# A change to a kernel

A Trainium2 kernel in Tile for eight cores. Each change is traced through the code before it is run; then its result is given, and at the end why.

## The inputs

From the reference program:

~~~python
kernel_name = 'mk_prb_d1_jaxref_r4_a9d5df'
~~~

The reference program's inputs, by name, type and shape, before any split over the cores:

~~~text
L0_attn_x: bfloat16 [8, 512, 256]
L0_attn_ln1_g: bfloat16 [256]
L0_attn_ln1_b: bfloat16 [256]
L0_attn_ln2_g: bfloat16 [256]
L0_attn_ln2_b: bfloat16 [256]
L0_attn_att_time_mix: bfloat16 [1, 1, 256]
L0_attn_att_combined_mix: bfloat16 [1, 1, 256]
L0_attn_time_decay: bfloat16 [256]
L0_attn_time_first: bfloat16 [256]
L0_attn_Wk: bfloat16 [256, 256]
L0_attn_Wv: bfloat16 [256, 256]
L0_attn_Wr: bfloat16 [256, 256]
L0_attn_Wo: bfloat16 [256, 256]
L0_attn_ffn_time_mix: bfloat16 [1, 1, 256]
L0_attn_ffn_combined_mix: bfloat16 [1, 1, 256]
L0_attn_Fk: bfloat16 [1024, 256]
L0_attn_Fv: bfloat16 [256, 1024]
L0_attn_Fr: bfloat16 [256, 256]
L0_ffn_norm_weight: bfloat16 [256]
L0_ffn_router_weight: bfloat16 [16, 256]
L0_ffn_router_bias: bfloat16 [16]
L0_ffn_fc1_weight: bfloat16 [16, 1024, 256]
L0_ffn_fc1_bias: bfloat16 [16, 1024]
L0_ffn_fc2_weight: bfloat16 [16, 256, 1024]
L0_ffn_fc2_bias: bfloat16 [16, 256]
~~~

## The kernel

This version passes the check below. Parts that the changes do not touch are left out, as marked.

~~~python
import numpy as np
import concourse.bass as bass
from concourse import mybir
BF = mybir.dt.bfloat16
F32 = mybir.dt.float32
I32 = mybir.dt.int32
U32 = mybir.dt.uint32
A = mybir.AluOpType
AF = mybir.ActivationFunctionType
AX = mybir.AxisListType
RG = [list(range(8))]
EPS = 1e-5
ROUNDS = 6
MESH = ("core_a", "core_b", "hbm")
def input_shard_spec():
    return {
        "L0_attn_x": (MESH, None, None),
        "L0_ffn_fc1_weight": (MESH, None, None),
        "L0_ffn_fc1_bias": (MESH, None),
        "L0_ffn_fc2_weight": (MESH, None, None),
        "L0_ffn_fc2_bias": (MESH, None),
    }
def kernel(tc, ins, outs):
    nc = tc.nc
    out = outs[0]
    V, S_, G, T, SY = nc.vector, nc.scalar, nc.gpsimd, nc.tensor, nc.sync
    with tc.sbuf_pool(name="cst", bufs=1) as cp, tc.sbuf_pool(name="wk", bufs=1) as wp, \
            tc.sbuf_pool(name="rot", bufs=2) as rp, tc.psum_pool(name="ps", bufs=2) as pp:
        def ps_tp():
            return pp.tile([128, 1024], BF, name="tp")
        def ps_sm():
            return pp.tile([128, 512], F32, name="sm")
        def ps_tk():
            return pp.tile([128, 512], F32, name="tk")
        def ps_mm():
            return pp.tile([128, 512], F32, name="mm")
        ET = mybir.EngineType
        F16 = mybir.dt.float16
        x = wp.tile([128, 4, 256], BF, name="x")
        SY.dma_start(out=x[:], in_=ins["L0_attn_x"][0].rearrange("(i p) f -> p i f", p=128))
        rw = cp.tile([16, 256], BF, name="rw")
        SY.dma_start(out=rw[:], in_=ins["L0_ffn_router_weight"][:, :])
        nw16 = cp.tile([16, 256], BF, name="nw16")
        SY.dma_start(out=nw16[:], in_=ins["L0_ffn_norm_weight"][:].unsqueeze(0).broadcast_to([16, 256]))
        def load_w(name, nb, cols, src):
            t = wp.tile([128, nb, cols], BF, name=name)
            SY.dma_start(out=t[:], in_=src.rearrange("(b p) f -> p b f", p=128))
            return t
        wk_n = load_w("wk_n", 2, 256, ins["L0_attn_Wk"][:, :])
        wv_n = load_w("wv_n", 2, 256, ins["L0_attn_Wv"][:, :])
        wnat = wp.tile([128, 4, 2048], BF, name="wnat", tag="big16")
        f1_n = [wnat[:, e].rearrange("p (b f) -> p b f", b=8) for e in range(2)]
        f2_n = [wnat[:, 2 + e].rearrange("p (b f) -> p b f", b=2) for e in range(2)]
        def load_f2(e):
            SY.dma_start(out=f2_n[e], in_=ins["L0_ffn_fc2_weight"][e].rearrange("(b p) f -> p b f", p=128))
        load_f2(0)
# ... lines 57 to 59 left out
        NV = len(vnames)
        vrow = cp.tile([NV, 256], BF, name="vrow")
# ... lines 62 to 65 left out
        b1row = cp.tile([16, 128], BF, name="b1row")
# ... lines 67 to 71 left out
        rb = cp.tile([128, 16], BF, name="rb")
# ... lines 73 to 77 left out
        b2row = cp.tile([1, 2, 256], BF, name="b2row")
# ... lines 79 to 81 left out
        idf = cp.tile([128, 128], F32, name="idf")
        V.memset(idf[:], 1.0)
        G.affine_select(idf[:], idf[:], pattern=[[-1, 128]], compare_op=A.is_equal, fill=0.0, base=0, channel_multiplier=1)
        tiny = cp.tile([128, 1], F32, name="tiny")
        V.memset(tiny[:], 1e-37)
        warm = cp.tile([128, 1], F32, name="warm")
        S_.activation(warm[:], tiny[:], AF.Exp)
        mhalf = cp.tile([128, 4], F32, name="mhalf")
        V.memset(mhalf[:], -0.5)
        phalf = cp.tile([16, 1], F32, name="phalf")
        V.memset(phalf[:], 0.5)
        onesb = cp.tile([128, 128], BF, name="onesb")
        V.memset(onesb[:], 1.0)
        onesf = cp.tile([128, 128], F32, name="onesf")
        V.memset(onesf[:], 1.0)
        eb = cp.tile([128, 128], F16, name="eb")
# ... lines 98 to 100 left out
        pidx = cp.tile([128, 1], I32, name="pidx")
        G.iota(pidx[:], pattern=[[0, 1]], base=0, channel_multiplier=1)
        rsel = []
        for h in range(2):
            t = cp.tile([16, 2, 4, 16], F32, name=f"rsel{h}")
# ... lines 106 to 109 left out
        em = cp.tile([128, 2], F32, name="em")
        V.memset(em[:], 1.0)
        G.affine_select(em[:], em[:], pattern=[[-64, 2]], compare_op=A.is_equal, fill=0.0, base=0, channel_multiplier=1)
        tri = cp.tile([128, 128], BF, name="tri")
        G.affine_select(tri[:], onesb[:], pattern=[[1, 128]], compare_op=A.is_ge, fill=0.0, base=0, channel_multiplier=-1)
        isl = rp.tile([128, 64], I32, name="isl", bufs=1)
        G.iota(isl[:], pattern=[[1, 64]], base=1, channel_multiplier=0)
        d0 = cp.tile([128, 64], F32, name="d0")
        V.memset(d0[:], 1.0)
        V.memset(d0[:, 32:33], 0.0)
        idb = cp.tile([128, 128], BF, name="idb")
        V.tensor_copy(idb[:], idf[:])
        jint = cp.tile([128, 1], I32, name="jint")
        V.tensor_scalar(out=jint[:], in0=pidx[:], scalar1=15, scalar2=None, op0=A.bitwise_and)
        gint = cp.tile([128, 1], I32, name="gint")
        V.tensor_scalar(out=gint[:], in0=pidx[:], scalar1=63, scalar2=None, op0=A.bitwise_and)
        jcol = cp.tile([128, 1], F32, name="jcol")
        V.tensor_copy(jcol[:], jint[:])
        gcol = cp.tile([128, 1], F32, name="gcol")
        V.tensor_copy(gcol[:], gint[:])
        bm = cp.tile([128, 1], F32, name="bm")
        V.tensor_scalar(out=bm[:], in0=gcol[:], scalar1=15.5, scalar2=None, op0=A.is_le)
        jp = cp.tile([128, 1], F32, name="jp")
        V.tensor_scalar(out=jp[:], in0=jcol[:], scalar1=0.5, scalar2=None, op0=A.is_ge)
        V.tensor_tensor(out=bm[:], in0=bm[:], in1=jp[:], op=A.mult)
        jt = cp.tile([128, 128], F32, name="jt")
        V.tensor_scalar(out=jt[:], in0=onesf[:], scalar1=jcol[:], scalar2=None, op0=A.mult)
        X1 = wp.tile([128, 2, 514], F32, name="X1")
        Ai = wp.tile([128, 2, 513], F32, name="Ai")
        Bi = wp.tile([128, 2, 513], F32, name="Bi")
        X3 = wp.tile([128, 2, 514], BF, name="X3")
# ... lines 141 to 145 left out
        sl_io = cp.tile([128, 64, 16], BF, name="sl_io")
# ... lines 147 to 151 left out
        xT = wp.tile([128, 2, 512], BF, name="xT")
        S_.copy(xT[:].rearrange("p k t -> p (k t)"), xtp[:])
        st = wp.tile([128, 4, 6], F32, name="st")
        mv = wp.tile([128, 4, 2], F32, name="mv")
# ... lines 156 to 159 left out
        vv = wp.tile([128, 4], F32, name="vv")
        V.tensor_scalar(out=vv[:], in0=mv[:, :, 1], scalar1=1.0 + EPS, scalar2=EPS * EPS, op0=A.mult, op1=A.add)
        s = wp.tile([128, 4], F32, name="s")
        G.tensor_tensor(out=s[:], in0=vv[:], in1=mhalf[:], op=A.pow)
        wp16 = wp.tile([16, 256], F32, name="wp16")
        V.tensor_tensor(out=wp16[:], in0=rw[:], in1=nw16[:], op=A.mult)
# ... lines 166 to 170 left out
        whl = wp.tile([128, 2, 2, 16], BF, name="whl")
        wtv = wtp[:, 0:32].rearrange("p (k e) -> p k e", k=2)
        V.tensor_copy(whl[:, :, 0, :], wtv)
        V.tensor_tensor(out=whl[:, :, 1, :], in0=wtv, in1=whl[:, :, 0, :], op=A.subtract)
        sq = wp.tile([16, 256], F32, name="sq")
        ss = wp.tile([16, 1], F32, name="ss")
        S_.activation(sq[:], wp16[:], AF.Square, accum_out=ss[:])
        bnd = wp.tile([16, 1], F32, name="bnd")
        G.tensor_tensor(out=bnd[:], in0=ss[:], in1=phalf[:], op=A.pow)
        sj = cp.tile([128, 128], F16, name="sj")
        V.scalar_tensor_tensor(out=sj[:], in0=sjp[:, 0:128], scalar=jcol[:], in1=eb[:], op0=A.is_equal, op1=A.mult)
        sjh = cp.tile([128, 128], F16, name="sjh")
        V.tensor_scalar(out=sjh[:], in0=sj[:], scalar1=-0.5, scalar2=None, op0=A.mult)
# ... lines 184 to 191 left out
        L = wp.tile([128, 4, 16], F32, name="L")
        mW = wp.tile([128, 4, 16], F32, name="mW")
        def b4(ap):
            return ap.unsqueeze(2).broadcast_to([128, 4, 16])
        def b16(ap):
            return ap.unsqueeze(1).broadcast_to([128, 4, 16])
        V.tensor_tensor(out=mW[:], in0=b4(mv[:, :, 0]), in1=b16(swp[:, 0:16]), op=A.mult)
        V.tensor_tensor(out=L[:], in0=lgp[:, 0:64].rearrange("p (i e) -> p i e", i=4), in1=mW[:], op=A.subtract)
        V.tensor_tensor(out=L[:], in0=L[:], in1=b4(s[:]), op=A.mult)
        lt = wp.tile([16, 514], F32, name="lt")
        V.tensor_scalar(out=lt[:, 512:513], in0=bnd[:], scalar1=-16.16, scalar2=None, op0=A.mult)
        V.tensor_scalar(out=lt[:, 513:514], in0=bnd[:], scalar1=32.32 / 16.0, scalar2=None, op0=A.mult)
# ... lines 204 to 208 left out
        lr = wp.tile([16, 514], F32, name="lr")
        with tc.collective(replica_groups=RG, shared_outs=[lr[:]], sems=1) as cc:
            (rv,) = cc.sems
            inc = cc.remote_dma_broadcast_einops(lr[:], lt[:], remote_sem=rv, rearrange="R (S e) f -> S (R e) f")
            cc.wait_inc(rv, inc, acquire=[lr[:]])
        vc = cp.tile([128, 48], F32, name="vc")
        def vec(n, k):
            return vc[:, k * 16 + n:k * 16 + n + 1]
        def tr_unit(o, nat, c0, n, blocks, scale=None, eng="a"):
            tp = ps_tp()
            for q, (k, b) in enumerate(blocks[c0:c0 + n]):
                T.transpose(tp[:, q * 128:(q + 1) * 128], nat[:, b, k * 128:(k + 1) * 128], idb[:])
            of = o[:].rearrange("p k c -> p (k c)")[:, c0 * 128:(c0 + n) * 128]
            src = tp[:, 0:n * 128]
            if scale is None:
                (V.tensor_copy if eng == "v" else S_.copy)(of, src)
            elif eng == "v":
                V.tensor_scalar(out=of, in0=src, scalar1=scale, scalar2=None, op0=A.mult)
            else:
                S_.activation(of, src, AF.Copy, scale=scale)
        def tr_units(name, nat, nb, nk, scale=None, eng="aa"):
            o = wp.tile([128, nk, nb * 128], BF, name=name)
            blocks = [(k, b) for k in range(nk) for b in range(nb)]
            us = []
            for n_, c0 in enumerate(range(0, len(blocks), 8)):
                sc = scale(n_) if callable(scale) else scale
                us.append(lambda c0=c0, sc=sc, en=eng[n_ % 2]: tr_unit(o, nat, c0, min(8, len(blocks)), blocks, sc, en))
            return o, us
        wkT, u_wk = tr_units("wkT", wk_n, 2, 2)
        wvT, u_wv = tr_units("wvT", wv_n, 2, 2)
        wrT, u_wr = tr_units("wrT", wr_n, 2, 2)
        woT, u_wo = tr_units("woT", wo_n, 2, 2, scale=0.5)
        fkT, u_fk = tr_units("fkT", fk_n, 8, 2, eng="av")
        frT, u_fr = tr_units("frT", fr_n, 2, 2)
        fvT, u_fv = tr_units("fvT", fv_n, 2, 8, scale=0.5, eng="av")
        f1T, f2T, u_f1, u_f2 = [], [], [], []
        for e in range(2):
            o, u = tr_units(f"f1T{e}", f1_n[e], 8, 2, scale=lambda k: vec(10, k), eng="av")
            f1T.append(o)
            u_f1 += u
            o, u = tr_units(f"f2T{e}", f2_n[e], 2, 8, eng="av")
            f2T.append(o)
            u_f2 += u
        ns = wp.tile([128, 4], F32, name="ns")
        zf = wp.tile([128, 4, 256], F32, name="zf", tag="t4a")
        z = wp.tile([128, 4, 256], BF, name="z")
        zl = wp.tile([128, 4, 256], BF, name="zl")
        c1 = cp.tile([128, 2, 2], F32, name="c1")
        ed = cp.tile([128, 2], F32, name="ed")
        eu = cp.tile([128, 2], F32, name="eu")
        def u_z():
            V.scalar_tensor_tensor(out=ns[:], in0=mv[:, :, 0], scalar=-1.0, in1=s[:], op0=A.mult, op1=A.mult)
            for i in range(4):
                G.tensor_scalar(out=zf[:, i, :], in0=x[:, i, :], scalar1=s[:, i:i + 1], scalar2=ns[:, i:i + 1], op0=A.mult, op1=A.add)
            for i in range(4):
                V.tensor_scalar(out=z[:, i, :], in0=x[:, i, :], scalar1=s[:, i:i + 1], scalar2=ns[:, i:i + 1], op0=A.mult, op1=A.add)
            for i in range(4):
                G.tensor_tensor(out=zl[:, i, :], in0=zf[:, i, :], in1=z[:, i, :], op=A.subtract)
        def u_vec():
            vtp = ps_tp()
            for k in range(2):
                T.transpose(vtp[:, k * 16:k * 16 + NV], vrow[:, k * 128:(k + 1) * 128], idb[0:NV, 0:NV])
            T.transpose(vtp[:, 32:48], b1row[:], idb[0:16, 0:16])
            for k in range(2):
                V.tensor_copy(vc[:, k * 16:k * 16 + NV], vtp[:, k * 16:k * 16 + NV])
            V.tensor_copy(vc[:, 32:48], vtp[:, 32:48])
            for k in range(2):
                S_.activation(ed[:, k:k + 1], vec(4, k), AF.Exp)
                S_.activation(eu[:, k:k + 1], vec(5, k), AF.Exp)
            S_.activation(ed[:], ed[:], AF.Exp, scale=-1.0)
            for blk, (tmi, cmi) in enumerate([(2, 3), (8, 9)]):
                for k in range(2):
                    V.tensor_scalar(out=c1[:, blk, k:k + 1], in0=vec(tmi, k), scalar1=-1.0, scalar2=1.0, op0=A.mult, op1=A.add)
                V.tensor_tensor(out=c1[:, blk, 0:1], in0=c1[:, blk, 0:1], in1=vec(cmi, 0), op=A.add)
        X1b = wp.tile([128, 2, 512], BF, name="X1b")
        xmf = wp.tile([128, 2, 512], F32, name="xmf", tag="t4b")
        xm = wp.tile([128, 2, 512], BF, name="xm")
        xml = wp.tile([128, 2, 512], BF, name="xml")
        kk = wp.tile([128, 2, 512], F32, name="kk")
        kv = wp.tile([128, 2, 512], F32, name="kv")
        th = wp.tile([128, 2, 512], BF, name="th")
        ys = wp.tile([128, 2, 512], BF, name="ys")
        z2 = wp.tile([128, 4, 256], BF, name="z2")
        st2 = wp.tile([128, 4, 6], F32, name="st2")
        mv2 = wp.tile([128, 4, 2], F32, name="mv2")
        s2 = wp.tile([128, 4], F32, name="s2")
        ns2 = wp.tile([128, 4], F32, name="ns2")
        vv2 = wp.tile([128, 4], F32, name="vv2")
        xm2 = wp.tile([128, 2, 512], BF, name="xm2")
        k2 = wp.tile([128, 8, 512], BF, name="k2")
        th2 = wp.tile([128, 4, 256], BF, name="th2")
        sk = wp.tile([128, 4, 256], F32, name="sk")
        def mix_parts(xo, X, blk, tmi, cmi, dt):
            t0 = rp.tile([128, 512], dt, name=f"mixt{blk}")
            G.tensor_scalar(out=t0[:], in0=X[:, 0, 1:513], scalar1=vec(tmi, 0), scalar2=0.0, op0=A.mult, op1=A.add)
            t1 = rp.tile([128, 512], dt, name=f"mixt{blk}")
            G.tensor_scalar(out=t1[:], in0=X[:, 1, 1:513], scalar1=vec(tmi, 1), scalar2=0.0, op0=A.mult, op1=A.add)
            yield
            V.scalar_tensor_tensor(out=xo[:, 0, :], in0=X[:, 0, 0:512], scalar=c1[:, blk, 0:1], in1=t0[:], op0=A.mult, op1=A.add)
            yield
            u_ = rp.tile([128, 512], dt, name=f"mixu{blk}", bufs=1)
            V.scalar_tensor_tensor(out=u_[:], in0=X[:, 1, 0:512], scalar=c1[:, blk, 1:2], in1=t1[:], op0=A.mult, op1=A.add)
            yield
            V.scalar_tensor_tensor(out=xo[:, 1, :], in0=X[:, 1, 2:514], scalar=vec(cmi, 1), in1=u_[:], op0=A.mult, op1=A.add)
            yield
        def att1():
            for k in range(2):
                zp = ps_mm()
                for i in range(4):
                    for n, part in enumerate((z, zl)):
                        T.matmul(zp[:, i * 128:(i + 1) * 128], part[:, i, k * 128:(k + 1) * 128], idb[:], start=n == 0, stop=n == 1)
                S_.activation(X1[:, k, 1:513], zp[:], AF.Identity, scale=vec(0, k), bias=vec(1, k))
                V.tensor_scalar(out=X1b[:, k, :], in0=zp[:], scalar1=vec(0, k), scalar2=vec(1, k), op0=A.mult, op1=A.add)
                yield
            yield from mix_parts(xmf, X1, 0, 2, 3, F32)
            for k in range(2):
                V.tensor_copy(xm[:, k, :], xmf[:, k, :])
                G.tensor_tensor(out=xml[:, k, :], in0=xmf[:, k, :], in1=xm[:, k, :], op=A.subtract)
            yield
            for m in range(2):
                vp = ps_mm()
                for k in range(2):
                    T.matmul(vp[:], wvT[:, k, m * 128:(m + 1) * 128], xm[:, k, :], start=k == 0, stop=k == 1)
                kp = ps_mm()
                for n, (part, k) in enumerate([(xm, 0), (xm, 1), (xml, 0), (xml, 1)]):
                    T.matmul(kp[:], wkT[:, k, m * 128:(m + 1) * 128], part[:, k, :], start=n == 0, stop=n == 3)
                yield
                km = rp.tile([128, 512], F32, name="km", bufs=1)
                V.tensor_scalar(out=km[:], in0=kp[:], scalar1=60.0, scalar2=None, op0=A.min)
                S_.activation(kk[:, m, :], km[:], AF.Exp)
                yield
                V.tensor_tensor(out=kv[:, m, :], in0=vp[:], in1=kk[:, m, :], op=A.mult)
                yield
                V.tensor_tensor_scan(out=Bi[:, m, 1:513], data0=ed[:, m:m + 1].broadcast_to([128, 512]), data1=kk[:, m, :],
                                     initial=0.0, op0=A.mult, op1=A.add)
                yield
                den = rp.tile([128, 512], F32, name="den", bufs=1)
                V.scalar_tensor_tensor(out=den[:], in0=kk[:, m, :], scalar=eu[:, m:m + 1], in1=Bi[:, m, 0:512], op0=A.mult, op1=A.add)
                rec = rp.tile([128, 512], F32, name="rec")
                for c in range(4):
                    V.reciprocal(out=rec[:, c * 128:(c + 1) * 128], in_=den[:, c * 128:(c + 1) * 128])
                    yield
                V.tensor_tensor_scan(out=Ai[:, m, 1:513], data0=ed[:, m:m + 1].broadcast_to([128, 512]), data1=kv[:, m, :],
                                     initial=0.0, op0=A.mult, op1=A.add)
                yield
                num = rp.tile([128, 512], F32, name="num")
                V.scalar_tensor_tensor(out=num[:], in0=kv[:, m, :], scalar=eu[:, m:m + 1], in1=Ai[:, m, 0:512], op0=A.mult, op1=A.add)
                G.tensor_tensor(out=num[:], in0=num[:], in1=rec[:], op=A.mult)
                nums.append(num)
                yield
        nums = []
        def att2():
            for m in range(2):
                rpz = ps_mm()
                for k in range(2):
                    T.matmul(rpz[:], wrT[:, k, m * 128:(m + 1) * 128], xm[:, k, :], start=k == 0, stop=k == 1)
                S_.activation(th[:, m, :], rpz[:], AF.Tanh, scale=0.5)
                yield
                V.scalar_tensor_tensor(out=ys[:, m, :], in0=th[:, m, :], scalar=1.0, in1=nums[m][:], op0=A.add, op1=A.mult)
                yield
            ops = []
            for h in range(2):
                op = ps_mm()
                ops.append(op)
                for i2 in range(2):
                    i = 2 * h + i2
                    reg = op[:, i2 * 256:(i2 + 1) * 256]
                    for k in range(2):
                        T.matmul(reg, ys[:, k, i * 128:(i + 1) * 128], woT[:, k, :], start=k == 0, stop=False)
                    for k in range(2):
                        T.matmul(op[:, i2 * 256 + k * 128:i2 * 256 + (k + 1) * 128], X1b[:, k, i * 128:(i + 1) * 128], idb[:],
                                 start=False, stop=k == 1)
            for i in range(4):
                V.bn_stats(st2[:, i, :], ops[i // 2][:, (i % 2) * 256:(i % 2 + 1) * 256])
            yield
            for i in range(4):
                V.bn_aggr(mv2[:, i, :], st2[:, i, :])
            V.tensor_scalar(out=vv2[:], in0=mv2[:, :, 1], scalar1=EPS, scalar2=None, op0=A.add)
            G.tensor_tensor(out=s2[:], in0=vv2[:], in1=mhalf[:], op=A.pow)
            yield
            V.scalar_tensor_tensor(out=ns2[:], in0=mv2[:, :, 0], scalar=-1.0, in1=s2[:], op0=A.mult, op1=A.mult)
            for i in range(4):
                reg = ops[i // 2][:, (i % 2) * 256:(i % 2 + 1) * 256]
                if i % 2:
                    V.tensor_scalar(out=z2[:, i, :], in0=reg, scalar1=s2[:, i:i + 1], scalar2=ns2[:, i:i + 1], op0=A.mult, op1=A.add)
                else:
                    S_.activation(z2[:, i, :], reg, AF.Identity, scale=s2[:, i:i + 1], bias=ns2[:, i:i + 1])
            yield
            ztp2 = ps_tp()
            for i in range(4):
                for k in range(2):
                    T.transpose(ztp2[:, k * 512 + i * 128:k * 512 + (i + 1) * 128], z2[:, i, k * 128:(k + 1) * 128], idb[:])
            S_.activation(X3[:, 0, 1:513], ztp2[:, 0:512], AF.Identity, scale=vec(6, 0), bias=vec(7, 0))
            V.tensor_scalar(out=X3[:, 1, 1:513], in0=ztp2[:, 512:1024], scalar1=vec(6, 1), scalar2=vec(7, 1), op0=A.mult, op1=A.add)
            yield
            yield from mix_parts(xm2, X3, 1, 8, 9, BF)
        def att3():
            for f in range(8):
                fp = ps_mm()
                for k in range(2):
                    T.matmul(fp[:], fkT[:, k, f * 128:(f + 1) * 128], xm2[:, k, :], start=k == 0, stop=k == 1)
                yield
                rl = rp.tile([128, 512], BF, name="rl")
                V.tensor_scalar(out=rl[:], in0=fp[:], scalar1=0.0, scalar2=None, op0=A.max)
                G.tensor_tensor(out=k2[:, f, :], in0=rl[:], in1=rl[:], op=A.mult)
                yield
            for h in range(2):
                rp2 = ps_mm()
                for i2 in range(2):
                    i = 2 * h + i2
                    for k in range(2):
                        T.matmul(rp2[:, i2 * 256:(i2 + 1) * 256], xm2[:, k, i * 128:(i + 1) * 128], frT[:, k, :], start=k == 0, stop=k == 1)
                S_.activation(th2[:, 2 * h:2 * h + 2, :].rearrange("p a f -> p (a f)"), rp2[:], AF.Tanh, scale=0.5)
                yield
                vp2 = ps_mm()
                for i2 in range(2):
                    i = 2 * h + i2
                    for f in range(8):
                        T.matmul(vp2[:, i2 * 256:(i2 + 1) * 256], k2[:, f, i * 128:(i + 1) * 128], fvT[:, f, :], start=f == 0, stop=f == 7)
                yield
                V.scalar_tensor_tensor(out=sk[:, 2 * h:2 * h + 2, :].rearrange("p a f -> p (a f)"),
                                       in0=th2[:, 2 * h:2 * h + 2, :].rearrange("p a f -> p (a f)"), scalar=1.0,
                                       in1=vp2[:], op0=A.add, op1=A.mult)
                yield
        def run(g, n=10 ** 6):
            for _ in range(n):
                try:
                    next(g)
                except StopIteration:
                    return
        g1, g2, g3 = att1(), att2(), att3()
        u_z()
        u_wk[0]()
        u_wv[0]()
        u_vec()
        Lb = wp.tile([128, 4, 16], F32, name="Lb")
        mx = wp.tile([128, 4], F32, name="mx")
        pe = wp.tile([128, 4, 16], F32, name="pe")
        V.tensor_tensor(out=Lb[:], in0=L[:], in1=b16(rb[:]), op=A.add)
        V.tensor_reduce(out=mx[:], in_=Lb[:], axis=AX.X, op=A.max)
        V.tensor_tensor(out=Lb[:], in0=Lb[:], in1=b4(mx[:]), op=A.subtract)
        S_.activation(pe[:], Lb[:], AF.Exp)
        P0, P1 = ps_tk(), ps_tk()
        rs0 = rsel[0][:].rearrange("r a b c -> r (a b c)")
        rs1 = rsel[1][:].rearrange("r a b c -> r (a b c)")
        ini = ps_sm()
        T.matmul(ini[:, 0:2], rs0, lr[:, 512:514], start=True, stop=True)
        T.matmul(P0[:], rs0, lr[:, 0:512], start=True, stop=True)
        T.matmul(P1[:], rs1, lr[:, 0:512], start=True, stop=True)
        tkp = ps_sm()
        for i in range(4):
            T.transpose(tkp[:, i * 16:(i + 1) * 16], lr[:, i * 128:(i + 1) * 128], idf[0:16, 0:16])
        ltk = wp.tile([128, 2, 8, 4], F32, name="ltk")
        V.tensor_copy(ltk[:].rearrange("p e r i -> p i r e"), tkp[:, 0:64].rearrange("p (i r e) -> p i r e", i=4, r=8))
        step = wp.tile([128, ROUNDS], F32, name="step")
        J = wp.tile([128, ROUNDS], F32, name="J")
        lo = wp.tile([128, ROUNDS], F32, name="lo")
        lj = wp.tile([128, ROUNDS], F32, name="lj")
        thr = wp.tile([128, ROUNDS], F32, name="thr")
        V.tensor_copy(lo[:, 0:1], ini[:, 0:1])
        V.scalar_tensor_tensor(out=thr[:, 0:1], in0=jcol[:], scalar=ini[:, 1:2], in1=lo[:, 0:1], op0=A.mult, op1=A.add)
        for r in range(ROUNDS):
            V.tensor_scalar(out=step[:, r:r + 1], in0=ini[:, 1:2], scalar1=1.0 / 16 ** r, scalar2=None, op0=A.mult)
        V.tensor_scalar(out=J[:], in0=step[:], scalar1=jcol[:], scalar2=None, op0=A.mult)
        stE = wp.tile([128, 2], F32, name="stE")
        V.tensor_scalar(out=stE[:], in0=em[:], scalar1=step[:, ROUNDS - 1:ROUNDS], scalar2=None, op0=A.mult)
        cD = wp.tile([128, ROUNDS], F16, name="cD")
        cA = wp.tile([128, ROUNDS], F16, name="cA")
        bb = wp.tile([128, ROUNDS], F16, name="bb")
        loE = wp.tile([128, 2], F32, name="loE")
        re = wp.tile([128, 2], F32, name="re")
        def fill_round(r):
            run(g1, 1)
            [u_wr[0], u_f2[0], u_f2[1], u_f2[2], u_f2[3], u_f1[0]][r]()
        fills = [lambda r=r: fill_round(r) for r in range(ROUNDS)]
        run(g1, 1)
        for r in range(ROUNDS):
            jk = rp.tile([128, 512], BF, name="jk")
            jk2 = rp.tile([128, 512], BF, name="jk2")
            with nc.allow_low_precision(reason="integers up to 512"):
                V.tensor_scalar(out=jk[:], in0=P0[:], scalar1=thr[:, r:r + 1], scalar2=None, op0=A.is_ge, op1=A.add,
                                accum_out=cD[:, r:r + 1])
                S_.activation(jk2[:], P1[:], AF.Sign, bias=thr[:, r:r + 1], scale=-1.0, accum_out=cA[:, r:r + 1])
            cnt = ps_sm()
            T.matmul(cnt[:, 0:1], sj[:], cD[:, r:r + 1], start=True, stop=False)
            T.matmul(cnt[:, 0:1], sjh[:], cA[:, r:r + 1], start=False, stop=True)
            if r + 1 < ROUNDS:
                V.tensor_tensor(out=lj[:, r + 1:r + 2], in0=J[:, r + 1:r + 2], in1=lo[:, r:r + 1], op=A.add)
            else:
                V.tensor_scalar(out=loE[:], in0=em[:], scalar1=lo[:, r:r + 1], scalar2=None, op0=A.mult)
            V.scalar_tensor_tensor(out=bb[:, r:r + 1], in0=cnt[:, 0:1], scalar=-768.0, in1=bm[:], op0=A.is_ge, op1=A.mult)
            npz = ps_sm()
            T.matmul(npz[:, 0:1], eb[:], bb[:, r:r + 1], start=True, stop=True)
            fills[r]()
            if r + 1 < ROUNDS:
                V.scalar_tensor_tensor(out=thr[:, r + 1:r + 2], in0=npz[:, 0:1], scalar=step[:, r:r + 1], in1=lj[:, r + 1:r + 2],
                                       op0=A.mult, op1=A.add)
                V.scalar_tensor_tensor(out=lo[:, r + 1:r + 2], in0=npz[:, 0:1], scalar=step[:, r:r + 1], in1=lo[:, r:r + 1],
# ... lines 507 to 511 left out
        mask = wp.tile([128, 64], BF, name="mask")
        V.tensor_tensor(out=mask[:].rearrange("p (e c) -> p e c", e=2), in0=ltk[:].rearrange("p e r i -> p e (r i)"),
                        in1=t2p[:, 0:2].unsqueeze(2).broadcast_to([128, 2, 32]), op=A.is_ge)
# ... lines 515 to 517 left out
        inc_t = wp.tile([128, 64], F32, name="inc_t")
        V.tensor_tensor_scan(out=inc_t[:], data0=d0[:], data1=wpp[:, 64:128], initial=0.0, op0=A.mult, op1=A.add)
        exc = wp.tile([128, 2, 8, 4], F32, name="exc")
        exf = exc[:].rearrange("p e r i -> p (e r i)")
        V.tensor_tensor(out=exf, in0=inc_t[:], in1=wpp[:, 64:128], op=A.subtract)
        pos = wp.tile([128, 64], F32, name="pos")
        V.tensor_tensor(out=pos[:], in0=exf, in1=wpp[:, 0:64], op=A.add)
        sel = wp.tile([128, 64], F32, name="sel")
        V.scalar_tensor_tensor(out=sel[:], in0=pos[:], scalar=256.0, in1=mask[:], op0=A.is_le, op1=A.mult)
        loc = wp.tile([128, 64], F32, name="loc")
        V.tensor_tensor(out=loc[:].rearrange("p (a i) -> p a i", i=4), in0=pos[:].rearrange("p (a i) -> p a i", i=4),
                        in1=exc[:].rearrange("p e r i -> p (e r) i")[:, :, 0:1].broadcast_to([128, 16, 4]), op=A.subtract)
        cms = wp.tile([128, 8, 4, 2], BF, name="cms")
        V.tensor_tensor(out=cms[:].rearrange("p r i e -> p e r i"), in0=loc[:].rearrange("p (e r i) -> p e r i", e=2, r=8),
                        in1=sel[:].rearrange("p (e r i) -> p e r i", e=2, r=8), op=A.mult)
        cmr = wp.tile([128, 8, 4, 2], BF, name="cmr")
        with tc.collective(replica_groups=RG, shared_outs=[cmr[:]], sems=1) as cc:
            (rv,) = cc.sems
            inc = cc.remote_dma_broadcast_einops(cmr[:], cms[:], remote_sem=rv, rearrange="R p S i e -> S p R i e")
            cc.wait_inc(rv, inc, acquire=[cmr[:]])
        run(g1, 3)
        u_f1[1]()
        u_f1[2]()
        cm = wp.tile([128, 4, 16], BF, name="cm")
        V.tensor_copy(cm[:].rearrange("p i (r e) -> p r i e", e=2), cmr[:])
        SM = wp.tile([128, 4, 64, 16], BF, name="SM")
        dp = [[ps_tk() for _ in range(2)], [ps_sm() for _ in range(2)]]
        for i in range(4):
            V.tensor_tensor(out=SM[:, i], in0=sl_io[:], in1=cm[:, i, :].unsqueeze(1).broadcast_to([128, 64, 16]), op=A.is_equal)
            for k in range(2):
                for h in range(2):
                    T.matmul(dp[k][h][:], z[:, i, k * 128:(k + 1) * 128],
                             SM[:, i, h * 32:(h + 1) * 32, :].rearrange("p l c -> p (l c)"), start=i == 0, stop=i == 3)
        xs_ = wp.tile([128, 8, 2, 2, 64], BF, name="xs_")
        for k in range(2):
            for h in range(2):
                o_ = xs_[:, :, k, :, h * 32:(h + 1) * 32]
                i_ = dp[k][h][:].rearrange("p (l r e) -> p r e l", r=8, e=2)
                if h == 0:
                    S_.copy(o_, i_)
                else:
                    V.tensor_copy(o_, i_)
        xr = wp.tile([128, 8, 2, 2, 64], BF, name="xr")
        with tc.collective(replica_groups=RG, shared_outs=[xr[:]], sems=1) as cc:
            (rv,) = cc.sems
            inc = cc.remote_dma_broadcast_einops(xr[:].rearrange("p r k e l -> p r (k e l)"), xs_[:].rearrange("p r k e l -> p r (k e l)"),
                                                 remote_sem=rv, rearrange="R p S f -> S p R f")
            cc.wait_inc(rv, inc, acquire=[xr[:]])
        run(g1)
        u_f1[3]()
        u_wo[0]()
        u_fk[0]()
        u_fk[1]()
        u_fr[0]()
        u_fv[0]()
        u_fv[1]()
        gp = wp.tile([128, 4, 16], F32, name="gp")
        msk = wp.tile([128, 4, 16], F32, name="msk")
        V.tensor_scalar(out=msk[:], in0=cm[:], scalar1=0.0, scalar2=None, op0=A.is_gt)
        V.tensor_tensor(out=gp[:], in0=pe[:], in1=msk[:], op=A.mult)
        gs = wp.tile([128, 4], F32, name="gs")
        V.tensor_reduce(out=gs[:], in_=gp[:], axis=AX.X, op=A.add)
        V.tensor_scalar(out=gs[:], in0=gs[:], scalar1=1e-37, scalar2=None, op0=A.max)
        V.reciprocal(out=gs[:], in_=gs[:])
        gb = wp.tile([128, 4, 16], BF, name="gb")
        V.tensor_tensor(out=gb[:], in0=gp[:], in1=b4(gs[:]), op=A.mult)
        ST = wp.tile([128, 4, 8, 128], BF, name="ST")
        def u_st(i):
            (G if i % 2 else V).tensor_tensor(out=SM[:, i], in0=SM[:, i], in1=gb[:, i, :].unsqueeze(1).broadcast_to([128, 64, 16]), op=A.mult)
            sv = SM[:, i].rearrange("p l (r e) -> p e l r", e=2)
            stp = ps_tp()
            for n in range(8):
                T.transpose(stp[:, n * 128:(n + 1) * 128], sv[:, n // 4, (n % 4) * 16:(n % 4 + 1) * 16, :], idb[:])
            V.tensor_copy(ST[:, i].rearrange("p n t -> p (n t)"), stp[:])
        ysend = wp.tile([128, 4, 2, 256], BF, name="ysend", tag="t4a")
        def fc2(e, m2):
            yp = ps_sm()
            for mi_ in range(2):
                mt = 2 * m2 + mi_
                reg = yp[:, mi_ * 256:(mi_ + 1) * 256]
                T.matmul(reg, onesb[0:1, :], b2row[:, e, :], start=True, stop=False)
                for f in range(8):
                    T.matmul(reg, hall[:, e, f, mt * 128:(mt + 1) * 128], f2T[e][:, f, :], start=False, stop=f == 7)
            V.tensor_copy(ysend[:, m2 * 2:m2 * 2 + 2, e, :], yp[:].rearrange("p (m f) -> p m f", m=2))
        hall = wp.tile([128, 2, 8, 512], BF, name="hall", tag="big16")
        for e in range(2):
            h_ = hall[:, e]
            for f in range(8):
                hp = ps_tk()
                for k in range(2):
                    T.matmul(hp[:], f1T[e][:, k, f * 128:(f + 1) * 128], xr[:, :, k, e, :], start=k == 0, stop=k == 1)
                S_.activation(h_[:, f, :].rearrange("p (l r) -> p r l", r=8), hp[:].rearrange("p (r l) -> p r l", r=8), AF.Gelu, bias=vc[:, 32 + e * 8 + f:33 + e * 8 + f])
                if e == 0:
                    run(g2, 2)
                else:
                    if f in (2, 5):
                        fc2(0, f // 3)
                    run(g3, 1)
        fc2(1, 0)
        fc2(1, 1)
        yr = wp.tile([128, 4, 2, 256], BF, name="yr", tag="t4b")
        with tc.collective(replica_groups=RG, shared_outs=[yr[:]], sems=1) as cc:
            (rv,) = cc.sems
            inc = cc.remote_dma_broadcast_einops(yr[:], ysend[:], remote_sem=rv, rearrange="R (l S) m e f -> S (l R) m e f")
            cc.wait_inc(rv, inc, acquire=[yr[:]])
        run(g2)
        run(g3)
        for i in range(4):
            u_st(i)
        fin = wp.tile([128, 4, 256], BF, name="fin")
        for h in range(2):
            ap_ = ps_mm()
            for i2 in range(2):
                i = 2 * h + i2
# ... lines 632 to 641 left out
        fa = wp.tile([128, 8, 4, 256], BF, name="fa", tag="big16")
# ... lines 643 to 650 left out
~~~

## The check

Each version is built for the chip and then run in the instruction-level simulator with its race detector on. The run must end, and the outputs must be finite and agree with the reference within bounds. A version can fail by a data race, a semaphore race, a deadlock, NaN or inf, wrong values, a read of memory that it has not written, or a refusal by the build. The simulator fills memory that was never written with NaN and refuses most reads of bytes that still belong to an earlier tile. Tile gives a tile its slot at its first write; tiles of one tag take their slots in the order in which the code first writes them, while other ready work may be reordered; a deadlock over slots is found when the kernel is built.

## Change 1, to the kernel above

~~~diff
--- before.py
+++ after.py
@@ -84,6 +84,8 @@
         G.affine_select(idf[:], idf[:], pattern=[[-1, 128]], compare_op=A.is_equal, fill=0.0, base=0, channel_multiplier=1)
         tiny = cp.tile([128, 1], F32, name="tiny")
         V.memset(tiny[:], 1e-37)
+        c60 = cp.tile([128, 1], F32, name="c60")
+        V.memset(c60[:], 60.0)
         warm = cp.tile([128, 1], F32, name="warm")
         S_.activation(warm[:], tiny[:], AF.Exp)
         mhalf = cp.tile([128, 4], F32, name="mhalf")
@@ -243,10 +245,10 @@
         fvT, u_fv = tr_units("fvT", fv_n, 2, 8, scale=0.5, eng="av")
         f1T, f2T, u_f1, u_f2 = [], [], [], []
         for e in range(2):
-            o, u = tr_units(f"f1T{e}", f1_n[e], 8, 2, scale=lambda k: vec(10, k), eng="av")
+            o, u = tr_units(f"f1T{e}", f1_n[e], 8, 2, scale=lambda k: vec(10, k), eng="aa")
             f1T.append(o)
             u_f1 += u
-            o, u = tr_units(f"f2T{e}", f2_n[e], 2, 8, eng="av")
+            o, u = tr_units(f"f2T{e}", f2_n[e], 2, 8, eng="aa")
             f2T.append(o)
             u_f2 += u
         ns = wp.tile([128, 4], F32, name="ns")
@@ -259,11 +261,10 @@
         def u_z():
             V.scalar_tensor_tensor(out=ns[:], in0=mv[:, :, 0], scalar=-1.0, in1=s[:], op0=A.mult, op1=A.mult)
             for i in range(4):
-                G.tensor_scalar(out=zf[:, i, :], in0=x[:, i, :], scalar1=s[:, i:i + 1], scalar2=ns[:, i:i + 1], op0=A.mult, op1=A.add)
-            for i in range(4):
-                V.tensor_scalar(out=z[:, i, :], in0=x[:, i, :], scalar1=s[:, i:i + 1], scalar2=ns[:, i:i + 1], op0=A.mult, op1=A.add)
-            for i in range(4):
-                G.tensor_tensor(out=zl[:, i, :], in0=zf[:, i, :], in1=z[:, i, :], op=A.subtract)
+                S_.activation(zf[:, i, :], x[:, i, :], AF.Identity, scale=s[:, i:i + 1], bias=ns[:, i:i + 1])
+            for i in range(4):
+                V.tensor_copy(z[:, i, :], zf[:, i, :])
+                V.tensor_tensor(out=zl[:, i, :], in0=zf[:, i, :], in1=z[:, i, :], op=A.subtract)
         def u_vec():
             vtp = ps_tp()
             for k in range(2):
@@ -311,61 +312,64 @@
             yield
             V.scalar_tensor_tensor(out=xo[:, 1, :], in0=X[:, 1, 2:514], scalar=vec(cmi, 1), in1=u_[:], op0=A.mult, op1=A.add)
             yield
-        def att1():
-            for k in range(2):
-                zp = ps_mm()
-                for i in range(4):
-                    for n, part in enumerate((z, zl)):
-                        T.matmul(zp[:, i * 128:(i + 1) * 128], part[:, i, k * 128:(k + 1) * 128], idb[:], start=n == 0, stop=n == 1)
-                S_.activation(X1[:, k, 1:513], zp[:], AF.Identity, scale=vec(0, k), bias=vec(1, k))
-                V.tensor_scalar(out=X1b[:, k, :], in0=zp[:], scalar1=vec(0, k), scalar2=vec(1, k), op0=A.mult, op1=A.add)
-                yield
-            yield from mix_parts(xmf, X1, 0, 2, 3, F32)
+        def x1(k):
+            zp = ps_mm()
+            for i in range(4):
+                for n, part in enumerate((z, zl)):
+                    T.matmul(zp[:, i * 128:(i + 1) * 128], part[:, i, k * 128:(k + 1) * 128], idb[:], start=n == 0, stop=n == 1)
+            S_.activation(X1[:, k, 1:513], zp[:], AF.Identity, scale=vec(0, k), bias=vec(1, k))
+        def xmcopy():
             for k in range(2):
                 V.tensor_copy(xm[:, k, :], xmf[:, k, :])
                 G.tensor_tensor(out=xml[:, k, :], in0=xmf[:, k, :], in1=xm[:, k, :], op=A.subtract)
-            yield
+                G.tensor_copy(X1b[:, k, :], X1[:, k, 1:513])
+        vps, recs = {}, {}
+        def vr_mm(m):
+            rpz = ps_mm()
+            for k in range(2):
+                T.matmul(rpz[:], wrT[:, k, m * 128:(m + 1) * 128], xm[:, k, :], start=k == 0, stop=k == 1)
+            S_.activation(th[:, m, :], rpz[:], AF.Tanh, scale=0.5)
+            vps[m] = ps_mm()
+            for k in range(2):
+                T.matmul(vps[m][:], wvT[:, k, m * 128:(m + 1) * 128], xm[:, k, :], start=k == 0, stop=k == 1)
+        def k_mm(m):
+            kp = ps_mm()
+            for n, (part, k) in enumerate([(xm, 0), (xm, 1), (xml, 0), (xml, 1)]):
+                T.matmul(kp[:], wkT[:, k, m * 128:(m + 1) * 128], part[:, k, :], start=n == 0, stop=n == 3)
+            km = rp.tile([128, 512], F32, name="km", bufs=1)
+            S_.activation(km[:], kp[:], AF.Relu, scale=-1.0, bias=c60[:])
+            S_.activation(kk[:, m, :], km[:], AF.Exp, scale=-1.0, bias=c60[:])
+        def wkv(m):
+            V.tensor_tensor(out=kv[:, m, :], in0=vps[m][:], in1=kk[:, m, :], op=A.mult)
+            G.tensor_scalar(out=th[:, m, :], in0=th[:, m, :], scalar1=1.0, scalar2=1.0, op0=A.mult, op1=A.add)
+            yield
+            V.tensor_tensor_scan(out=Bi[:, m, 1:513], data0=ed[:, m:m + 1].broadcast_to([128, 512]), data1=kk[:, m, :],
+                                 initial=0.0, op0=A.mult, op1=A.add)
+            yield
+            den = rp.tile([128, 512], F32, name="den", bufs=1)
+            V.scalar_tensor_tensor(out=den[:], in0=kk[:, m, :], scalar=eu[:, m:m + 1], in1=Bi[:, m, 0:512], op0=A.mult, op1=A.add)
+            yield
+            V.tensor_tensor_scan(out=Ai[:, m, 1:513], data0=ed[:, m:m + 1].broadcast_to([128, 512]), data1=kv[:, m, :],
+                                 initial=0.0, op0=A.mult, op1=A.add)
+            num = rp.tile([128, 512], F32, name="num")
+            G.tensor_scalar(out=num[:], in0=kv[:, m, :], scalar1=eu[:, m:m + 1], scalar2=0.0, op0=A.mult, op1=A.add)
+            G.tensor_tensor(out=num[:], in0=num[:], in1=Ai[:, m, 0:512], op=A.add)
+            G.tensor_tensor(out=num[:], in0=num[:], in1=th[:, m, :], op=A.mult)
+            yield
+            rec = rp.tile([128, 512], F32, name="rec")
+            for c in range(4):
+                V.reciprocal(out=rec[:, c * 128:(c + 1) * 128], in_=den[:, c * 128:(c + 1) * 128])
+                if c < 3:
+                    yield
+            V.tensor_tensor(out=ys[:, m, :], in0=num[:], in1=rec[:], op=A.mult)
+            yield
+        def att1():
             for m in range(2):
-                vp = ps_mm()
-                for k in range(2):
-                    T.matmul(vp[:], wvT[:, k, m * 128:(m + 1) * 128], xm[:, k, :], start=k == 0, stop=k == 1)
-                kp = ps_mm()
-                for n, (part, k) in enumerate([(xm, 0), (xm, 1), (xml, 0), (xml, 1)]):
-                    T.matmul(kp[:], wkT[:, k, m * 128:(m + 1) * 128], part[:, k, :], start=n == 0, stop=n == 3)
-                yield
-                km = rp.tile([128, 512], F32, name="km", bufs=1)
-                V.tensor_scalar(out=km[:], in0=kp[:], scalar1=60.0, scalar2=None, op0=A.min)
-                S_.activation(kk[:, m, :], km[:], AF.Exp)
-                yield
-                V.tensor_tensor(out=kv[:, m, :], in0=vp[:], in1=kk[:, m, :], op=A.mult)
-                yield
-                V.tensor_tensor_scan(out=Bi[:, m, 1:513], data0=ed[:, m:m + 1].broadcast_to([128, 512]), data1=kk[:, m, :],
-                                     initial=0.0, op0=A.mult, op1=A.add)
-                yield
-                den = rp.tile([128, 512], F32, name="den", bufs=1)
-                V.scalar_tensor_tensor(out=den[:], in0=kk[:, m, :], scalar=eu[:, m:m + 1], in1=Bi[:, m, 0:512], op0=A.mult, op1=A.add)
-                rec = rp.tile([128, 512], F32, name="rec")
-                for c in range(4):
-                    V.reciprocal(out=rec[:, c * 128:(c + 1) * 128], in_=den[:, c * 128:(c + 1) * 128])
-                    yield
-                V.tensor_tensor_scan(out=Ai[:, m, 1:513], data0=ed[:, m:m + 1].broadcast_to([128, 512]), data1=kv[:, m, :],
-                                     initial=0.0, op0=A.mult, op1=A.add)
-                yield
-                num = rp.tile([128, 512], F32, name="num")
-                V.scalar_tensor_tensor(out=num[:], in0=kv[:, m, :], scalar=eu[:, m:m + 1], in1=Ai[:, m, 0:512], op0=A.mult, op1=A.add)
-                G.tensor_tensor(out=num[:], in0=num[:], in1=rec[:], op=A.mult)
-                nums.append(num)
-                yield
-        nums = []
+                if m:
+                    vr_mm(1)
+                    k_mm(1)
+                yield from wkv(m)
         def att2():
-            for m in range(2):
-                rpz = ps_mm()
-                for k in range(2):
-                    T.matmul(rpz[:], wrT[:, k, m * 128:(m + 1) * 128], xm[:, k, :], start=k == 0, stop=k == 1)
-                S_.activation(th[:, m, :], rpz[:], AF.Tanh, scale=0.5)
-                yield
-                V.scalar_tensor_tensor(out=ys[:, m, :], in0=th[:, m, :], scalar=1.0, in1=nums[m][:], op0=A.add, op1=A.mult)
-                yield
             ops = []
             for h in range(2):
                 op = ps_mm()
@@ -409,7 +413,10 @@
                     T.matmul(fp[:], fkT[:, k, f * 128:(f + 1) * 128], xm2[:, k, :], start=k == 0, stop=k == 1)
                 yield
                 rl = rp.tile([128, 512], BF, name="rl")
-                V.tensor_scalar(out=rl[:], in0=fp[:], scalar1=0.0, scalar2=None, op0=A.max)
+                if f % 4 == 3:
+                    V.tensor_scalar(out=rl[:], in0=fp[:], scalar1=0.0, scalar2=None, op0=A.max)
+                else:
+                    S_.activation(rl[:], fp[:], AF.Relu)
                 G.tensor_tensor(out=k2[:, f, :], in0=rl[:], in1=rl[:], op=A.mult)
                 yield
             for h in range(2):
@@ -437,17 +444,20 @@
                 except StopIteration:
                     return
         g1, g2, g3 = att1(), att2(), att3()
+        u_wk[0]()
         u_z()
-        u_wk[0]()
+        u_vec()
+        u_f2[0]()
         u_wv[0]()
-        u_vec()
+        x1(0)
         Lb = wp.tile([128, 4, 16], F32, name="Lb")
         mx = wp.tile([128, 4], F32, name="mx")
         pe = wp.tile([128, 4, 16], F32, name="pe")
-        V.tensor_tensor(out=Lb[:], in0=L[:], in1=b16(rb[:]), op=A.add)
-        V.tensor_reduce(out=mx[:], in_=Lb[:], axis=AX.X, op=A.max)
-        V.tensor_tensor(out=Lb[:], in0=Lb[:], in1=b4(mx[:]), op=A.subtract)
-        S_.activation(pe[:], Lb[:], AF.Exp)
+        def u_pe():
+            V.tensor_tensor(out=Lb[:], in0=L[:], in1=b16(rb[:]), op=A.add)
+            V.tensor_reduce(out=mx[:], in_=Lb[:], axis=AX.X, op=A.max)
+            V.tensor_tensor(out=Lb[:], in0=Lb[:], in1=b4(mx[:]), op=A.subtract)
+            S_.activation(pe[:], Lb[:], AF.Exp)
         P0, P1 = ps_tk(), ps_tk()
         rs0 = rsel[0][:].rearrange("r a b c -> r (a b c)")
         rs1 = rsel[1][:].rearrange("r a b c -> r (a b c)")
@@ -467,21 +477,26 @@
         thr = wp.tile([128, ROUNDS], F32, name="thr")
         V.tensor_copy(lo[:, 0:1], ini[:, 0:1])
         V.scalar_tensor_tensor(out=thr[:, 0:1], in0=jcol[:], scalar=ini[:, 1:2], in1=lo[:, 0:1], op0=A.mult, op1=A.add)
-        for r in range(ROUNDS):
-            V.tensor_scalar(out=step[:, r:r + 1], in0=ini[:, 1:2], scalar1=1.0 / 16 ** r, scalar2=None, op0=A.mult)
-        V.tensor_scalar(out=J[:], in0=step[:], scalar1=jcol[:], scalar2=None, op0=A.mult)
         stE = wp.tile([128, 2], F32, name="stE")
-        V.tensor_scalar(out=stE[:], in0=em[:], scalar1=step[:, ROUNDS - 1:ROUNDS], scalar2=None, op0=A.mult)
         cD = wp.tile([128, ROUNDS], F16, name="cD")
         cA = wp.tile([128, ROUNDS], F16, name="cA")
         bb = wp.tile([128, ROUNDS], F16, name="bb")
         loE = wp.tile([128, 2], F32, name="loE")
         re = wp.tile([128, 2], F32, name="re")
-        def fill_round(r):
-            run(g1, 1)
-            [u_wr[0], u_f2[0], u_f2[1], u_f2[2], u_f2[3], u_f1[0]][r]()
-        fills = [lambda r=r: fill_round(r) for r in range(ROUNDS)]
-        run(g1, 1)
+        gx = mix_parts(xmf, X1, 0, 2, 3, F32)
+        def p0():
+            x1(1)
+            u_f2[1]()
+            run(gx, 1)
+        def p1():
+            u_wr[0]()
+            u_f2[2]()
+        def p4():
+            vr_mm(0)
+            u_pe()
+        nop = lambda: None
+        dfill = [nop, nop, lambda: run(gx, 1), lambda: run(gx, 1), lambda: run(gx, 1), xmcopy]
+        fills = [p0, p1, u_f2[3], u_f1[0], u_f1[1], p4]
         for r in range(ROUNDS):
             jk = rp.tile([128, 512], BF, name="jk")
             jk2 = rp.tile([128, 512], BF, name="jk2")
@@ -489,6 +504,12 @@
                 V.tensor_scalar(out=jk[:], in0=P0[:], scalar1=thr[:, r:r + 1], scalar2=None, op0=A.is_ge, op1=A.add,
                                 accum_out=cD[:, r:r + 1])
                 S_.activation(jk2[:], P1[:], AF.Sign, bias=thr[:, r:r + 1], scale=-1.0, accum_out=cA[:, r:r + 1])
+            if r == 0:
+                for r in range(ROUNDS):
+                    V.tensor_scalar(out=step[:, r:r + 1], in0=ini[:, 1:2], scalar1=1.0 / 16 ** r, scalar2=None, op0=A.mult)
+                V.tensor_scalar(out=J[:], in0=step[:], scalar1=jcol[:], scalar2=None, op0=A.mult)
+                V.tensor_scalar(out=stE[:], in0=em[:], scalar1=step[:, ROUNDS - 1:ROUNDS], scalar2=None, op0=A.mult)
+            dfill[r]()
             cnt = ps_sm()
             T.matmul(cnt[:, 0:1], sj[:], cD[:, r:r + 1], start=True, stop=False)
             T.matmul(cnt[:, 0:1], sjh[:], cA[:, r:r + 1], start=False, stop=True)
@@ -535,9 +556,10 @@
             (rv,) = cc.sems
             inc = cc.remote_dma_broadcast_einops(cmr[:], cms[:], remote_sem=rv, rearrange="R p S i e -> S p R i e")
             cc.wait_inc(rv, inc, acquire=[cmr[:]])
-        run(g1, 3)
-        u_f1[1]()
+        k_mm(0)
         u_f1[2]()
+        u_f1[3]()
+        run(g1, 1)
         cm = wp.tile([128, 4, 16], BF, name="cm")
         V.tensor_copy(cm[:].rearrange("p i (r e) -> p r i e", e=2), cmr[:])
         SM = wp.tile([128, 4, 64, 16], BF, name="SM")
@@ -548,6 +570,7 @@
                 for h in range(2):
                     T.matmul(dp[k][h][:], z[:, i, k * 128:(k + 1) * 128],
                              SM[:, i, h * 32:(h + 1) * 32, :].rearrange("p l c -> p (l c)"), start=i == 0, stop=i == 3)
+        run(g1, 1)
         xs_ = wp.tile([128, 8, 2, 2, 64], BF, name="xs_")
         for k in range(2):
             for h in range(2):
@@ -563,14 +586,10 @@
             inc = cc.remote_dma_broadcast_einops(xr[:].rearrange("p r k e l -> p r (k e l)"), xs_[:].rearrange("p r k e l -> p r (k e l)"),
                                                  remote_sem=rv, rearrange="R p S f -> S p R f")
             cc.wait_inc(rv, inc, acquire=[xr[:]])
-        run(g1)
-        u_f1[3]()
         u_wo[0]()
+        run(g1, 3)
         u_fk[0]()
         u_fk[1]()
-        u_fr[0]()
-        u_fv[0]()
-        u_fv[1]()
         gp = wp.tile([128, 4, 16], F32, name="gp")
         msk = wp.tile([128, 4, 16], F32, name="msk")
         V.tensor_scalar(out=msk[:], in0=cm[:], scalar1=0.0, scalar2=None, op0=A.is_gt)
@@ -608,12 +627,17 @@
                     T.matmul(hp[:], f1T[e][:, k, f * 128:(f + 1) * 128], xr[:, :, k, e, :], start=k == 0, stop=k == 1)
                 S_.activation(h_[:, f, :].rearrange("p (l r) -> p r l", r=8), hp[:].rearrange("p (r l) -> p r l", r=8), AF.Gelu, bias=vc[:, 32 + e * 8 + f:33 + e * 8 + f])
                 if e == 0:
-                    run(g2, 2)
+                    run(g1, 1)
+                    if f in (2, 3, 4):
+                        [u_fr[0], u_fv[0], u_fv[1]][f - 2]()
                 else:
                     if f in (2, 5):
                         fc2(0, f // 3)
-                    run(g3, 1)
+                    run(g1, 1)
+        run(g1)
+        run(g2, 1)
         fc2(1, 0)
+        run(g2, 3)
         fc2(1, 1)
         yr = wp.tile([128, 4, 2, 256], BF, name="yr", tag="t4b")
         with tc.collective(replica_groups=RG, shared_outs=[yr[:]], sems=1) as cc:
~~~

### Trace

1. Hunks, in order.
 - `c60`, a [128,1] F32 constant set to 60.0.
 - `f1T`/`f2T` evacuation moves from `"av"` to `"aa"`, so all on ScalarE.
 - `u_z`: `zf` on ScalarE, then `z` and `zl` on VectorE.
 - `att1` is split into `x1`, `xmcopy`, `vr_mm`, `k_mm`, `wkv`; PSUM tag `mm` (2 slots), rot tags `km`, `den`, `num`, `rec`.
 - `att2` loses its tanh and `ys` part.
 - `att3`: six of eight `rl` go to ScalarE.
 - The order of early units changes; `u_pe` becomes a function.
 - The search set-up moves into the round loop under `if r == 0:`; new lists `dfill` and `fills`, indexed by `r`.
 - `k_mm(0)`, `run(g1, ...)`, `run(g2, ...)` calls are placed anew.

2. `c60`: `V.memset(c60[:], 60.0)` precedes every use. `S_.activation(km[:], kp[:], AF.Relu, scale=-1.0, bias=c60[:])` gives max(60-k, 0), and Exp with scale -1 and bias 60 gives exp(min(k, 60)). The old clamp is reproduced. The operand is a [128,1] pointer, which the Trainium skill's ScalarE page allows for bias.

3. `u_z`: `zf[:, i, :]` is written by `S_.activation(... scale=s[:, i:i + 1], bias=ns[:, i:i + 1])`, with `s` and `ns` written earlier. `z` copies `zf`, and `zl` reads both after. The writers come first under the same names.

4. The early calls: `u_wk[0]`, `u_z`, `u_vec`, `u_f2[0]`, `u_wv[0]`, `x1(0)`. `x1(0)` needs `z`, `zl`, `vec(0,0)`, `vec(1,0)`; `u_z` and `u_vec` supply them. It writes `X1[:, 0, 1:513]`. Only k=0 is done here; `X1[:, 1, 1:513]` is left to `x1(1)` in `p0`.

5. Intended schedule of the rounds: `dfill` = nop, nop, gx, gx, gx, `xmcopy`; `fills` = `p0`, `p1`, `u_f2[3]`, `u_f1[0]`, `u_f1[1]`, `p4`. Does each producer precede its reader if the index runs 0..5? `p0` makes `X1[:,1]` and gives gx its first step (`t0`, `t1`), trips 2 to 4 give the other three steps, `xmcopy` follows in trip 5, `p1` has made `wrT` before `p4` calls `vr_mm(0)`. With an honest index the order is sound.

6. Is the index honest? The moved block reads:
 `if r == 0:`
 `    for r in range(ROUNDS):`
 `        V.tensor_scalar(out=step[:, r:r + 1], ...)`
 It reuses the name `r` of the enclosing `for r in range(ROUNDS)`. Python has one `r` in this function scope. Before the change the set-up loop stood outside, ahead of the round loop, so reuse was harmless. Now, in trip 0, the inner loop leaves `r` = 5, and the remainder of trip 0 runs with 5. The outer iterator still yields 1 for the next trip.

7. Trip 0 by hand.
 - With r = 0: `jk` reads `thr[:, 0:1]` and writes `cD[:, 0:1]`; the Sign activation writes `cA[:, 0:1]`. Both inputs are written.
 - The block writes `step[:, 0:6]`, `J`, `stE`. Now r = 5.
 - `dfill[r]()` is `dfill[5]`, that is `xmcopy`. Its first line is `V.tensor_copy(xm[:, k, :], xmf[:, k, :])`. Who wrote `xmf`? Only `gx = mix_parts(xmf, X1, ...)` does, through `xo`, and no `run(gx, 1)` has been issued: `p0` has not run and the entries 2 to 4 of `dfill` have not run. `xmf` has no write at all before this read. It also copies `X1[:, 1, 1:513]`, which `x1(1)` has not written.
 - `T.matmul(cnt[:, 0:1], sj[:], cD[:, r:r + 1], ...)` reads `cD[:, 5:6]`, while only column 0 has been written. `cA[:, 5:6]` likewise.
 - `r + 1 < ROUNDS` is 6 < 6, false, so `loE` is made from `lo[:, 5:6]`; only `lo[:, 0:1]` exists, written by `V.tensor_copy(lo[:, 0:1], ini[:, 0:1])`.
 - `fills[5]` is `p4`: `vr_mm(0)` reads `wrT`, whose transposes are in `p1` and have not run.
 - The second `if r + 1 < ROUNDS` is skipped, so `thr[:, 1:2]` and `lo[:, 1:2]` are not made.

8. Could a hidden line write these bytes earlier? `cD`, `cA`, `lo` and `thr` are created in printed lines just above the loop, and the only lines between are printed; none writes column 5. The left-out lines 507 to 511 follow in the loop's tail, after the reads. That closes the doubt on the unseen lines.

9. Trip 1 (r = 1): `scalar1=thr[:, 1:2]` is read on VectorE and as bias on ScalarE, never written. Trip 2 and on: `run(gx, 1)` reads `X1[:, 1, 1:513]`; `x1(1)` lives in `p0` = `fills[0]`, which no trip ever calls, as trip 0 used entry 5. `u_f2[1]` in `p0` is skipped too, so the second half of `f2T0` stays unwritten for `fc2(0, ...)`. Trip 5 calls `xmcopy` and `p4` a second time. The damage thus persists and is not merely a reordering.

10. Would dependency tracking repair it? Tile orders a read behind writes already traced; a write traced later is ordered after the read, as WAR. So the later gx writes cannot serve trip 0's `xmcopy`, on any schedule.

11. Remaining places, briefly. `wkv`: for m = 0, `th` and `vps[0]` come from `vr_mm(0)`, `kk` from `k_mm(0)` before `run(g1, 1)`. `vps[0]` and `kp` occupy the two `mm` slots, and no third `mm` tile is asked for before `kv` reads `vps[0]` there. `G.tensor_scalar` on `th` and the GpSimd ops on `num` have SBUF operands only, so the PSUM ban does not touch them. `run(g2, 1)` follows `run(g1)`, so `ys` is complete before `att2`. No extra fault is needed here.

12. Weighing: the shadowed `r` is certain, at trace time, on every schedule. The first results are reads of never-written bytes: `xmf` in `xmcopy`, then `cD[:, 5:6]`, `cA[:, 5:6]`, `lo[:, 5:6]`, then `thr[:, 1:2]`. A build refusal over a tile read before its first write, or NaN as the reported form, are less likely names for the same fault. The forecast is a failure by a read of unwritten memory.

Verdict before the run: it reads memory that it has not written, or goes out of bounds (chance of passing: 2 in 100).

### Result

The version read memory that it had not written, or went out of bounds.

~~~text
concourse.bass_interp.WorkerFailure: Worker process crashed during simulation: 1 (exit code 1), 2 (exit code 1), 4 (exit code 1), 5 (exit code 1), 6 (exit code 1), 7 (exit code 1), 8 (exit code 1)
Worker 1 raised RuntimeError: Attempt to read data for sbuf tensor X1_207 (id: 45) accessed memory that's uninitialized
(The other workers' errors are in this exception's `raised`, and on stderr.)
~~~

## Trying a fix

Steps 6 and 7 found this fault: the inner `for r in range(ROUNDS):` leaves `r` at 5, so trip 0 calls `xmcopy`. The unwritten `X1_207` read is its copy of `X1[:, 1, 1:513]`, due from `x1(1)`. The set-up loop needs its own index name.

~~~diff
--- before.py
+++ after.py
@@ -506,6 +506,6 @@
                 S_.activation(jk2[:], P1[:], AF.Sign, bias=thr[:, r:r + 1], scale=-1.0, accum_out=cA[:, r:r + 1])
             if r == 0:
-                for r in range(ROUNDS):
-                    V.tensor_scalar(out=step[:, r:r + 1], in0=ini[:, 1:2], scalar1=1.0 / 16 ** r, scalar2=None, op0=A.mult)
+                for q in range(ROUNDS):
+                    V.tensor_scalar(out=step[:, q:q + 1], in0=ini[:, 1:2], scalar1=1.0 / 16 ** q, scalar2=None, op0=A.mult)
                 V.tensor_scalar(out=J[:], in0=step[:], scalar1=jcol[:], scalar2=None, op0=A.mult)
                 V.tensor_scalar(out=stE[:], in0=em[:], scalar1=step[:, ROUNDS - 1:ROUNDS], scalar2=None, op0=A.mult)
~~~

With its own index `q`, the set-up leaves `r` at 0, so `p0` runs `x1(1)` before any step of `gx`, and `xmcopy` comes after all four. In the code, `ini` is still read before `cnt` is first written. The patch adds no tile. The risk is a fault hidden so far, in the `mm` rotation or in the bf16 rounding of `th` plus 1; the `mm` order checks out by hand, so a pass is likely. Chance of passing: 90 in 100.

The patched version passed the check.

The run confirms that the separate index `q` is enough; the patched version was not run on a chip. The patch cures the fault: it restores the traced order of the rounds, adds no ordering of its own and gives up no part of the change. Filling `step`, `J` and `stE` ahead of the round loop, as before the change, should serve too, but that was not run and would give up the move. The cause's "The unwritten `X1_207` read is its copy" is only likely: the message names no instruction, and the steps of `gx` read those bytes too.

## Why change 1 failed

The Python code decides the case: one function scope holds one `r`, and a `for` statement rebinds it for the rest of the outer loop's body. Before the change the set-up loop ended ahead of the round loop, whose iterator then set the index anew on each trip.

A chip would be harmed too, by the code: half of `X1` is never computed, and trip 0 reads `cD[:, 5:6]` before any write.

The trace in hindsight. The forecast was right, by the true cause. Step 6 decided it; steps 7 and 9 followed the rebound `r` to the calls that came too early or not at all.

Step 12 is not borne out in its order: "The first results are reads of never-written bytes: `xmf` in `xmcopy`, then `cD[:, 5:6]`". Worker 1 reported `X1`, whose missing write steps 7 and 9 had recorded; the other workers' texts are not printed. Step 12's open doubt over a build refusal or NaN is settled: the program was built and the simulator objected to the read.

The further unwritten reads named (`cA`, `lo`, `thr`, `wrT`, second half of `f2T0`) have the same cause, and the patched version has none of them.

To carry over. When a set-up loop is moved inside another Python loop, check whether it reuses the outer index while the rest of the body still reads it, and if so follow the rebound value through every later indexed list, column and condition of that trip.
